# A change to a kernel

A Trainium2 kernel in Tile. Each change is traced through the code before it is run; then its result is given, and at the end why.

## The inputs

From the reference program:

~~~python
kernel_name = 'mk_gnn_preln_d1_gnn_r8_bad59f'
def setup_inputs(seed: int=0):
    np.random.seed(seed)
    _w = jnp.asarray
    def _rec_inputs():
        import jax
        import jax.numpy as jnp
        _gk = jax.random.key(seed)
        x = -0.0003713 + 1 * jax.random.normal(jax.random.fold_in(_gk, 1), (12500, 256), jnp.float32)
        src = jax.random.randint(jax.random.fold_in(_gk, 2), (200000,), 0, 12500, jnp.int32)
        dst = jnp.minimum((12500 * jax.random.uniform(jax.random.fold_in(_gk, 3), (200000,)) ** 2.0).astype(jnp.int32), 99999)
        _o = jnp.argsort(dst, stable=True)
        src = src[_o]
        dst = dst[_o]
        return (x, src, dst)
    x, src, dst = _rec_inputs()
    def _L0_gnn_setup():
        import jax, jax.numpy as jnp
        import numpy as np
        N, HID, HEADS = (6250, 256, 8)
        D = HID // HEADS
        E = 100000
        def _gnn_layer(x, edge_index, Wq, bq, Wk, bk, Wv, bv, Wskip, bskip, gamma, beta):
            n = x.shape[0]
            src, dst = (edge_index[0], edge_index[1])
            q = (x @ Wq + bq).reshape(n, HEADS, D)
            k = (x @ Wk + bk).reshape(n, HEADS, D)
            v = (x @ Wv + bv).reshape(n, HEADS, D)
            logits = jnp.einsum('ehd,ehd->eh', q[dst], k[src]) / jnp.sqrt(jnp.float32(D))
            seg_max = jax.ops.segment_max(logits, dst, num_segments=n)
            expv = jnp.exp(logits - seg_max[dst])
            denom = jax.ops.segment_sum(expv, dst, num_segments=n)
            attn = expv / denom[dst]
            agg = jax.ops.segment_sum(attn[:, :, None] * v[src], dst, num_segments=n)
            out = agg.reshape(n, HID) + (x @ Wskip + bskip)
            h = jax.nn.gelu(out, approximate=False)
            y = x + h
            mu = jnp.mean(y, axis=-1, keepdims=True)
            var = jnp.var(y, axis=-1, keepdims=True)
            return (y - mu) / jnp.sqrt(var + 1e-05) * gamma + beta
        key = jax.random.key(seed)
        ks = jax.random.split(key, 12)
        s = 0.02
        x = jax.random.normal(ks[0], (N, HID), dtype=jnp.float32)
        edge_index = jax.random.randint(ks[1], (2, E), 0, N, dtype=jnp.int64)
        Wq = jax.random.normal(ks[2], (HID, HID), dtype=jnp.float32) * s
        bq = jnp.zeros((HID,), dtype=jnp.float32)
        Wk = jax.random.normal(ks[3], (HID, HID), dtype=jnp.float32) * s
        bk = jnp.zeros((HID,), dtype=jnp.float32)
        Wv = jax.random.normal(ks[4], (HID, HID), dtype=jnp.float32) * s
        bv = jnp.zeros((HID,), dtype=jnp.float32)
        Wskip = jax.random.normal(ks[5], (HID, HID), dtype=jnp.float32) * s
        bskip = jnp.zeros((HID,), dtype=jnp.float32)
        gamma = jnp.ones((HID,), dtype=jnp.float32)
        beta = jnp.zeros((HID,), dtype=jnp.float32)
        return {'x': x, 'edge_index': edge_index, 'Wq': Wq, 'bq': bq, 'Wk': Wk, 'bk': bk, 'Wv': Wv, 'bv': bv, 'Wskip': Wskip, 'bskip': bskip, 'gamma': gamma, 'beta': beta}
    _L0_gnn_all = _L0_gnn_setup()
    _L0_gnn_in = {k: v for k, v in _L0_gnn_all.items() if k in ('Wq', 'bq', 'Wk', 'bk', 'Wv', 'bv', 'Wskip', 'bskip', 'gamma', 'beta')}
    del _L0_gnn_all
    return {'x': x, 'src': src, 'dst': dst, 'L0_gnn_Wq': _L0_gnn_in['Wq'], 'L0_gnn_bq': _L0_gnn_in['bq'], 'L0_gnn_Wk': _L0_gnn_in['Wk'], 'L0_gnn_bk': _L0_gnn_in['bk'], 'L0_gnn_Wv': _L0_gnn_in['Wv'], 'L0_gnn_bv': _L0_gnn_in['bv'], 'L0_gnn_Wskip': _L0_gnn_in['Wskip'], 'L0_gnn_bskip': _L0_gnn_in['bskip'], 'L0_gnn_gamma': _L0_gnn_in['gamma'], 'L0_gnn_beta': _L0_gnn_in['beta']}
~~~

## The kernel

This version passes the check below. Parts that the changes do not touch are left out, as marked.

~~~python
import math
from contextlib import ExitStack
import concourse.bass as bass
import concourse.tile as tile
from concourse import mybir
from concourse._compat import with_exitstack
from concourse.bass import ds
from concourse.masks import make_identity
F32 = mybir.dt.float32
BF16 = mybir.dt.bfloat16
I32 = mybir.dt.int32
AF = mybir.ActivationFunctionType
# ... lines 13 to 17 left out
P = 128
HEADS = 8
# ... lines 20 to 22 left out
S = 8
K = 3
CH = K * P
# ... lines 26 to 39 left out
def gnn_kernel(ctx: ExitStack, tc: tile.TileContext, x, src, dst, Wq, bq, Wk, bk, Wv, bv,
               Wskip, bskip, gamma, beta, out):
    nc = tc.nc
    N, HID = x.shape
    E = src.shape[0]
    D = HID // HEADS
    KC = HID // P
    SUMS = HEADS * (D + 1)
    KV = 2 * HID
    NBLK = N // P + 1
    NP = NBLK * P
    NB = next(n for n in (7, 6, 5, 4, 3, 2, 1) if NBLK % n == 0)
# ... lines 52 to 70 left out
    def weights(t, w):
        return nc.sync.dma_start(t, w.rearrange("(c p) n -> p c n", p=P))
# ... lines 73 to 98 left out
    def transposed(pool, psum, h):
        ps = psum.tile([P, KC, P], F32, name="ps_t")
        for c in range(KC):
            nc.tensor.transpose(ps[:, c, :], h[:, c * P:(c + 1) * P], ident)
        hT = pool.tile([P, KC, P], F32, name="hT")
# ... lines 104 to 114 left out
    def project(between):
# ... lines 116 to 123 left out
        with tc.tile_pool(name="proj_c", bufs=1) as cpool, \
                tc.tile_pool(name="proj", bufs=2) as pool, \
                tc.tile_pool(name="proj_ps", bufs=2, space=PSUM) as psum:
            def load(b0, n):
                xt = pool.tile([P, 6, HID], F32, name="x_in", bufs=3)[:, :n, :]
# ... lines 129 to 146 left out
            def prepare(g):
# ... lines 148 to 151 left out
                xt = x_in[g]
# ... lines 153 to 174 left out
            for g, (b0, n) in enumerate(zip(starts, sizes)):
# ... lines 176 to 197 left out
                for b in range(n):
                    hT, turned = transposed(pool, psum, h[:, b, :])
# ... lines 200 to 211 left out
    def queries(q_tab):
        with tc.tile_pool(name="qry", bufs=2) as pool, \
                tc.tile_pool(name="qry_ps", bufs=2, space=PSUM) as psum:
            for b in range(NBLK):
                h = pool.tile([P, HID], F32, name="h_q")
                nc.sync.dma_start(h, h_tab[b * P:(b + 1) * P, :])
                hT, _ = transposed(pool, psum, h)
# ... lines 219 to 226 left out
    def finish(pool, psum, n, xt, sums, weights, h, b_s, bet, o):
# ... lines 228 to 233 left out
        for b in range(n):
            hT, _ = transposed(pool, psum, h[:, b, :])
# ... lines 236 to 253 left out
    NST = -(-(LEN + LEN // 128) // (CH - 1))
    KL = next(n for n in range(1, K + 1)
# ... lines 256 to 263 left out
    idx = pl.tile([P, S, K, NST], I32, name="idx")
# ... lines 265 to 271 left out
    with tc.tile_pool(name="pln", bufs=1) as pool, tc.tile_pool(name="pln_e", bufs=1) as ep, \
            tc.tile_pool(name="pln_ps", bufs=1, space=PSUM) as psum:
        at = []
# ... lines 275 to 281 left out
    with tc.If(fits > 0) as branch:
        table = dram.tile([S, NT, SUMS], F32, name="table")
# ... lines 284 to 286 left out
    with branch.Else():
        gtab = dram.tile([NP + P, SUMS + HEADS], F32, name="gtab")
# ... lines 289 to 291 left out
        with tc.tile_pool(name="gfin", bufs=2) as pool, \
                tc.tile_pool(name="gfin_c", bufs=1) as cpool, \
                tc.tile_pool(name="gfin_ps", bufs=2, space=PSUM) as psum:
# ... lines 295 to 298 left out
            for b0 in range(0, NBLK, NB):
                xt = pool.tile([P, NB, HID], F32, name="x_f")
                sums = pool.tile([P, NB, SUMS], F32, name="sums")
# ... lines 302 to 304 left out
                if blocks < NB:
                    nc.vector.memset(xt[:, blocks, :], 0.0)
                if blocks:
                    nc.sync.dma_start(xt[:, :blocks, :], x[b0 * P:(b0 + blocks) * P, :]
                                      .rearrange("(b p) d -> p b d", p=P))
                if blocks < NB and N % P:
                    nc.sync.dma_start(xt[:N % P, blocks, :], x[(b0 + blocks) * P:, :])
                for t, tab, w in ((sums, gtab, SUMS), (h, h_tab, HID)):
                    nc.sync.dma_start(t, tab[b0 * P:(b0 + NB) * P, :w]
                                      .rearrange("(b p) d -> p b d", p=P))
                s4 = sums.rearrange("p b (h d) -> p b h d", h=HEADS)
                finish(pool, psum, NB, xt, s4[:, :, :, :D], s4[:, :, :, D], h, b_s, bet, o)
# ... lines 317 to 344 left out
def early_rows(tc, pool, psum, src, n, NST, ident, late):
# ... lines 346 to 348 left out
    nc.sync.dma_start(rows_i, bass.AP(tensor=src.tensor,
                                      offset=src.offset + EARLY * STEP + (K - 1) * P - 1,
# ... lines 351 to 353 left out
    ps = psum.tile([P, K, NST], F32, name="ps_i")
    late(nc.tensor.transpose(ps[:, 0, :n], rows_f, ident[:n, :n]))
    at = pool.tile([P, n], I32, name="rows_at")
    nc.vector.tensor_copy(at, ps[:, 0, :n])
    return at
def gather_early(nc, pool, x, at, x_early):
    n, _, HID = x_early.shape
# ... lines 361 to 371 left out
def make_plan(tc, pool, ep, psum, src, dst, N, LEN, NST, SLACK, NT, dram, ident, flag, idx, d0_row,
              slot_row, e_tab, pen_tab, products, early):
# ... lines 374 to 397 left out
    gathers = early()
# ... lines 399 to 421 left out
    step = pool.tile([NST, 1], F32, name="step")
    nc.gpsimd.iota(step, pattern=[[0, 1]], base=0, channel_multiplier=STEP,
                   allow_small_or_imprecise_dtypes=True)
    at = pool.tile([NST, S], F32, name="at_f")
# ... lines 426 to 441 left out
    for s in range(S):
        ps = psum.tile([P, K, NST], F32, name="ps_i")
        for j in range(K):
# ... lines 445 to 458 left out
    turn = pool.tile([NST, S], F32, name="turn")
    nc.vector.tensor_tensor(turn, df[:, :, CH - 1], last, op=OP.min)
    nc.vector.tensor_sub(turn, turn, d0)
# ... lines 462 to 466 left out
    line = pool.tile([1, 2, S], F32, name="line")
# ... lines 468 to 498 left out
    nc.vector.tensor_scalar(full, done, float(P), None, op0=OP.is_ge)
# ... lines 500 to 550 left out
    ps = psum.tile([1, 3, P], F32, name="ps_w")
# ... lines 552 to 566 left out
    slot = pool.tile([NST, CH], F32, name="slot_n")
    nc.gpsimd.iota(slot, pattern=[[1, CH]], base=0, channel_multiplier=0,
                   allow_small_or_imprecise_dtypes=True)
# ... lines 570 to 586 left out
    pen = pool.tile([NST, S, CH + 1], F32, name="pen", tag="sch")
    nc.vector.memset(pen[:, :, 0:1], -BIG)
    nc.vector.memset(pen[:, :, CH:], -BIG)
    nc.vector.tensor_tensor(pen[:, :, 1:CH], dl[:, :, 1:], dl[:, :, :CH - 1], op=OP.is_equal)
    nc.vector.tensor_scalar(pen[:, :, 1:CH], pen[:, :, 1:CH], BIG, -BIG, op0=OP.mult,
                            op1=OP.add)
    for i in range(2):
        nc.gpsimd.dma_start(pen_tab[:, i], pen)
# ... lines 595 to 602 left out
    row(5, lambda t: nc.vector.tensor_tensor(t, dl, turn[:, :, None].to_broadcast([NST, S, CH]),
# ... lines 604 to 613 left out
    ps = psum.tile([2, P], F32, name="ps_w")
# ... lines 615 to 687 left out
def walk_streams(tc, N, HID, NST, KL, many, ident, idx, d0_row, slot_row, near, near_n, e_tab, pen_tab, h_tab,
# ... lines 689 to 691 left out
    KV = kv_tab.shape[1]
    SUMS = HID + HEADS
    D = HID // HEADS
    SH = S * HEADS
    KC = HID // P
# ... lines 697 to 700 left out
    def keep(ins):
        before = latest.get(ins.ins.engine)
        if before is not None:
            tc.add_manual_dep(ins.ins, before, mybir.DependencyInfo(
                mybir.DependencyClass.NoSync, mybir.DependencyReason.DATA), reason="kept order")
        latest[ins.ins.engine] = ins.ins.name
        return ins
    def loaded(a, most):
        return nc.values_load_multi_w_load_instructions(
            a, engines=[SP], min_val=0, max_val=most,
            skip_runtime_bounds_check_because=IN_RANGE)[1]
    class Pair:
        own, depth = "", 2
        def __init__(self, pool, m, ps_h, ps_o, keep):
            self.pool, self.m, self.ps_h, self.ps_o, self.keep = pool, m, ps_h, ps_o, keep
        def places(self):
# ... lines 717 to 726 stand in the diff
            rows = loaded(slot_row[0:1, self.m, 2:4], S * NT - P)
            for b, (node, row) in enumerate(zip(nodes, rows)):
                self.keep(nc.sync.dma_start(self.sums[:, b, :], tab[ds(row, P), :]))
                self.keep(nc.sync.dma_start(self.x[:, b, :], x[ds(node, P), :]))
                self.keep(nc.sync.dma_start(self.h[:, b, :], h_tab[ds(node, P), :]))
        def divisors(self):
            self.den = self.pool.tile([P, 2, HEADS], F32, name="den")
            self.keep(nc.vector.tensor_scalar(self.den, self.sums[:, :, :HEADS], 1e-30, None,
                                              op0=OP.max))
            self.keep(nc.vector.reciprocal(self.den, self.den))
        def turn(self):
            ps = self.ps_h()
            for b in range(2):
# ... lines 740 to 746 stand in the diff
                self.o.rearrange("p b (h d) -> p b h d", h=HEADS),
                self.sums[:, :, HEADS:].rearrange("p b (h d) -> p b h d", h=HEADS),
                self.den[:, :, :, None].to_broadcast([P, 2, HEADS, D])))
        def skip(self):
            self.ps = self.ps_o()
            self.keep(nc.tensor.matmul(self.ps, one_row, b_s3, start=True, stop=False,
                                       skip_group_check=True))
            for b in range(2):
                for c in range(KC):
                    self.keep(nc.tensor.matmul(self.ps[:, b, :], self.hT[:, b, c, :], w_s[:, c, :],
                                               start=False, stop=False, skip_group_check=True))
# ... lines 758 to 763 left out
        def stats(self):
            self.keep(nc.vector.tensor_add(self.g, self.g, self.h))
            st = self.pool.tile([P, 2, 6], F32, name="st")
            self.mv = self.pool.tile([P, 2, 2], F32, name="mv" + self.own, bufs=self.depth)
            for b in range(2):
                self.keep(nc.vector.bn_stats(st[:, b, :], self.g[:, b, :]))
            for b in range(2):
                self.keep(nc.vector.bn_aggr(self.mv[:, b, :], st[:, b, :]))
        def root(self):
            self.rstd = self.pool.tile([P, 2], F32, name="rstd" + self.own, bufs=self.depth)
            self.keep(nc.scalar.activation(self.rstd, self.mv[:, :, 1], AF.Sqrt, bias=eps))
# ... lines 775 to 795 left out
        def store(self, b):
            if b == 0 and not self.own:
                self.nodes = loaded(slot_row[0:1, self.m, 0:2], N - P)
            self.keep(nc.sync.dma_start(out[ds(self.nodes[b], P), :], self.y[:, b, :]))
    class Last(Pair):
        own, depth = "_l", 4
        def __init__(self, pool, m, room, ps_h, ps_o, keep):
            Pair.__init__(self, pool, m, ps_h, ps_o, keep)
            self.room = room
        def places(self):
            room = self.room
            self.sums = room[:, :2 * SUMS].rearrange("p (b d) -> p b d", b=2)
            self.x = room[:, 2 * SUMS:2 * SUMS + 2 * HID].rearrange("p (b d) -> p b d", b=2)
            self.h = room[:, 2 * SUMS + 2 * HID:2 * SUMS + 4 * HID].rearrange(
                "p (b d) -> p b d", b=2)
            self.o = self.g = self.sums[:, :, HEADS:]
            self.y = self.x
        def fetch_rows(self):
            self.places()
            self.nodes = loaded(slot_row[0:1, self.m, 0:2], N - P)
            for b, node in enumerate(self.nodes):
                self.keep(nc.sync.dma_start(self.x[:, b, :], x[ds(node, P), :]))
                self.keep(nc.sync.dma_start(self.h[:, b, :], h_tab[ds(node, P), :]))
        def find_sums(self):
            self.rows = loaded(slot_row[0:1, self.m, 2:4], S * NT - P)
        def fetch_sums(self):
            for b, row in enumerate(self.rows):
                self.keep(nc.sync.dma_start(self.sums[:, b, :], tab[ds(row, P), :]))
    rest = []
    with ExitStack() as es:
# ... lines 826 to 828 left out
        gath = pool_of("gath", 6)
        early = pool_of("early", 3)
        hold = pool_of("hold", 2)
        hot = pool_of("hot", 2)
        work = pool_of("work", 2)
        fin = pool_of("fin", 2)
# ... lines 835 to 840 left out
        low0 = one.tile([SH, 1], F32, name="low0")
# ... lines 842 to 851 left out
        def table_of(function):
            keep(nc.scalar.activation(dummy[:, 1:2], dummy[:, 0:1], function))
        def tiles_of(c):
            return KL if c == NST - 1 else K
        step = [dict() for _ in range(NST + 3)]
        def where(s):
            return (0, NARROW[s], WNN) if s in NARROW else (s // 2 - 1, s % 2 * WN, WN)
        def prefetch(c):
            g = step[c]
            g["et"] = early.tile([6 * S, CH], BF16, name="et")
# ... lines 862 to 873 stand in the diff
        def turn_windows(c, part):
            g = step[c]
            tiles = (range(1), range(1, 3))[part]
            ps = hot_ps.tile([P, 2, KC, P], F32, name="ps_hot")[:, :len(tiles)]
            for b, i in enumerate(tiles):
                for k in range(KC):
                    keep(nc.tensor.transpose(ps[:, b, k, :], g["hw"][:, i, k * P:(k + 1) * P],
                                             ident))
            g["hwT"] = hold.tile([P, 2, KC, P], F32, name="hwT", bufs=1)[:, :len(tiles)]
            keep(nc.scalar.copy(g["hwT"], ps))
        def queries(c, part):
            g = step[c]
            if part == 0:
                g["qw"] = hold.tile([P, 3, HID], F32, name="qw")
# ... lines 888 to 892 left out
            for b in range(n):
                for k in range(KC):
                    keep(nc.tensor.matmul(ps[:, b, :], g["hwT"][:, b, k, :], w_q[:, k, :],
                                          start=False, stop=k == KC - 1, skip_group_check=True))
            keep(nc.scalar.copy(g["qw"][:, tiles, :], ps))
        def gather(c, j):
            t = gath.tile([P, S, KV], F32, name="kv")
            for s in range(1 if is_early(c) and j == K - 1 else 0, S):
# ... lines 901 to 903 left out
            step[c].setdefault("kv", []).append(t)
        def gather_next(c, j):
            if c + 2 < NST and j < tiles_of(c + 2):
                gather(c + 2, j)
        def is_early(c):
            return EARLY <= c < NST - 1
        def early_fetch(c):
            if is_early(c):
                step[c]["xe"] = hold.tile([P, HID], F32, name="xe")
                keep(nc.sync.dma_start(step[c]["xe"], x_early[c - EARLY]))
        def early_stats(c):
            g = step[c]
            st = hold.tile([P, 6], F32, name="st_e")
            g["mv"] = hold.tile([P, 2], F32, name="mv_e")
            g["rs"] = hold.tile([P, 2], F32, name="rs_e")
            keep(nc.vector.bn_stats(st, g["xe"]))
            keep(nc.vector.bn_aggr(g["mv"], st))
        def early_root(c):
            g = step[c]
            keep(nc.scalar.activation(g["rs"][:, 0:1], g["mv"][:, 1:2], AF.Sqrt, bias=eps))
        def early_normal(c):
            g = step[c]
            keep(nc.vector.reciprocal(g["rs"][:, 0:1], g["rs"][:, 0:1]))
            keep(nc.vector.scalar_tensor_tensor(g["rs"][:, 1:2], g["mv"][:, 0:1], -1.0,
                                                g["rs"][:, 0:1], op0=OP.mult, op1=OP.mult))
            keep(nc.scalar.activation(g["xe"], g["xe"], AF.Relu, scale=g["rs"][:, 0:1],
                                      bias=g["rs"][:, 1:2]))
        def early_turn(c):
            g = step[c]
            ps = hot_ps.tile([P, 2, KC, P], F32, name="ps_hot")[:, 0]
            for k in range(KC):
                keep(nc.tensor.transpose(ps[:, k, :], g["xe"][:, k * P:(k + 1) * P], ident))
            g["xT"] = hold.tile([P, KC, P], F32, name="xT_e", bufs=1)
            keep(nc.scalar.copy(g["xT"], ps))
        def early_project(c):
            g = step[c]
            ps = hot_ps.tile([P, 2 * HID], F32, name="ps_hot")
            keep(nc.tensor.matmul(ps, one_row, b_kv3.rearrange("o b d -> o (b d)"), start=True,
                                  stop=False, skip_group_check=True))
            for k in range(KC):
                keep(nc.tensor.matmul(ps, g["xT"][:, k, :], w_kv[:, k, :], start=False,
                                      stop=k == KC - 1, skip_group_check=True))
            keep(nc.scalar.copy(g["kv"][K - 1][:, 0, :], ps))
# ... lines 947 to 954 left out
        def hot_n(c, j):
            n = near_n.shape[1]
            if j == 0:
                step[c]["to_n"] = hot.tile([P, K, n], F32, name="to_n", bufs=1)
            ps = hot_ps.tile([P, S * WN], F32, name="ps_hot")[:, :n]
            keep(nc.tensor.matmul(ps, step[c]["et"][:, j * P:(j + 1) * P], near_n, start=True,
                                  stop=True))
            keep(nc.scalar.activation(step[c]["to_n"][:, j, :], ps, AF.Relu, scale=-1.0,
                                      bias=ones))
        def spread(c, j, half):
            g = step[c]
            ps = qe_ps.tile([P, 2, 2, HID], F32, name="ps_qe")
            for a in range(2):
                for b in range(2):
                    r = slice(b * WN, (b + 1) * WN)
                    keep(nc.tensor.matmul(ps[:, b, a, :],
                                          g["to_e"][r, 2 * half + a, j * P:(j + 1) * P],
                                          g["qw"][r, (half + a) * half, :], start=True, stop=True))
            g["qe", half] = ps
        def times(c, j, half):
            g = step[c]
            k = g["kv"][j][:, 4 * half:4 * half + 4, :HID].rearrange("p (a b) d -> p a b d", a=2)
            keep(nc.vector.tensor_tensor(k, g["qe", half].rearrange("p b a d -> p a b d"), k,
                                         op=OP.mult))
        def total(c, j):
            g = step[c]
            if j == 0:
                g["L"] = work.tile([P, K, SH], F32, name="L")
            keep(nc.vector.tensor_reduce(g["L"][:, j, :].rearrange("p (s h) -> p s h", s=S),
                                         g["kv"][j][:, :, :HID].rearrange(
                                             "p s (h d) -> p s h d", h=HEADS),
                                         AX.X, OP.add))
        def turn(c, j):
            g = step[c]
            if j == 0:
                g["xt"] = xt_ps.tile([P, 512], F32, name="ps_x")
            keep(nc.tensor.transpose(g["xt"][:SH, j * P:(j + 1) * P], g["L"][:, j, :], ident))
            if j == 0:
                keep(nc.scalar.copy(g["xt"][:SH, 0:1],
                                    low0 if c == 0 else step[c - 1]["M"][:, CH - 1:]))
        def maxima(c):
            g = step[c]
            n = tiles_of(c) * P
            X, R, pen = g["xt"][:SH, :n], g["xt"][SH:, :n], g["pen"]
            M = g["M"] = work.tile([SH, CH], F32, name="M")[:, :n]
            W = g["W"] = work.tile([SH, CH], F32, name="W", bufs=1)[:, :n]
            keep(nc.vector.tensor_tensor_scan(R, pen[:SH, :n], X, -BIG, op0=OP.add, op1=OP.max))
            keep(nc.vector.tensor_tensor_scan(mirrored(M, 0, n), mirrored(pen[SH:, :], 1, n),
                                              mirrored(R, 0, n), -BIG, op0=OP.add, op1=OP.max))
            keep(nc.vector.tensor_tensor(W, X, M, op=OP.subtract))
# ... lines 1005 to 1018 stand in the diff
                                    g["w"][:, j, :].rearrange("p (s h) -> p s h", s=S)))
        def weigh(c, j):
            g = step[c]
            t = g["vw"][j]
            wj = g["w"][:, j, :].rearrange("p (s h) -> p s h", s=S)
            keep(nc.vector.tensor_tensor(
                t[:, :, HEADS:].rearrange("p s (h d) -> p s h d", h=HEADS),
                wj[:, :, :, None].to_broadcast([P, S, HEADS, D]),
                g["kv"][j][:, :, HID:].rearrange("p s (h d) -> p s h d", h=HEADS), op=OP.mult))
            if j == 0:
                keep(nc.vector.tensor_tensor(t[:, :, :HEADS], wj, wden[c % 2], op=OP.mult))
        def add_up(c, i, tiles=range(K)):
            g = step[c]
            streams = [s for s in range(S) if where(s)[0] == i]
            if tiles[0] == 0:
                g["ps", i] = (hot_ps.tile([P, 2 * HID], F32, name="ps_hot")
                              if i == 1 or i == 2 and c > NST - 3 else
                              ag_ps.tile([P, 2 * HID], F32, name="ps_a"))[:, :SUMS]
            ps = g["ps", i]
            for j in tiles:
                for s in streams:
                    _, at, w = where(s)
                    keep(nc.tensor.matmul(ps[at:at + w, :],
                                          g["to_n"][:, j, i * P + at:i * P + at + w],
                                          g["vw"][j][:, s, :], start=j == 0,
                                          stop=j == tiles_of(c) - 1, skip_group_check=True))
            if tiles[-1] < tiles_of(c) - 1:
                return
            if i == 0:
                g["sums"] = work.tile([P, 3, SUMS], F32, name="sums_w", bufs=1)
                g["nodes"] = nodes(c)
            keep(nc.scalar.copy(g["sums"][:, i, :], ps))
            if c + 1 < NST:
                for s in streams:
                    at = where(s)[1]
                    keep(nc.scalar.copy(step[c + 1]["kv"][0][0:1, s, HID - HEADS:],
                                        ps[at:at + 1, :]))
            for s in streams:
                _, at, w = where(s)
                keep(nc.sync.dma_start(table[s, ds(g["nodes"][s], USED[w]), :],
                                       g["sums"][at + 1:at + 1 + USED[w], i, :]))
        due = {}
        for m in range(NPAIR):
            due.setdefault(min(NST, FIN_FIRST + m * FIN_RATE // 32), []).append(m)
        assert all(len(ms) == 1 for c, ms in due.items() if c < NST)
        rest = due.get(NST - 1, []) + due.get(NST, [])
        extra = [m for m in rest if m >= SURE]
        rest = [m for m in rest if m < SURE]
        prefetch(0)
# ... lines 1068 to 1089 stand in the diff
            hot_e(1, i)
        for j in range(K - 1):
            for half in range(2):
                times(0, j, half)
                spread(0, j + 1, half)
            total(0, j)
            if j == 0:
                nc.vector.memset(step[0]["kv"][0][0:1, :, HID - HEADS:], 0.0)
            turn(0, j)
        assert len(rest) <= 4
        lasts, banks = [], {}
        def room(i):
            if i % 2 == 0:
                room.tile = gath.tile([P, S, KV], F32, name="kv").rearrange("p s d -> p (s d)")
            half = S * KV // 2
            return room.tile[:, i % 2 * half:i % 2 * half + half]
# ... lines 1106 to 1111 left out
        def last(i):
            if i < len(rest):
                lasts.append(Last(fin, rest[i], room(i),
                                  lambda: hot_ps.tile([P, 2, KC, P], F32, name="ps_hot"),
                                  bank(i), keep))
                lasts[i].fetch_rows()
        pair = before = None
        for c in range(NST - 1):
            pair_next = None
            if c in due:
                pair_next = Pair(fin, due[c][0],
                                 lambda: hot_ps.tile([P, 2, KC, P], F32, name="ps_hot"),
# ... lines 1124 to 1146 stand in the diff
                pair.turn()
                pair.divisors()
# ... lines 1149 to 1168 stand in the diff
                before.store(1)
            if c == NST - 2:
                for i in range(4):
                    last(i)
            if pair:
                pair.add()
            if c + 2 < NST:
# ... lines 1176 to 1227 stand in the diff
        c = NST - 1
        for j in range(tiles_of(c)):
            if tiles_of(c) == K and j < 2:
                times(c, K - 1, j)
            hot_n(c, j)
            if tiles_of(c) == K and j == 1:
                total(c, K - 1)
        if tiles_of(c) == K:
            turn(c, K - 1)
        maxima(c)
        if pair:
            table_of(AF.Gelu)
            pair.divisors()
            pair.divide()
        if before:
            before.factors()
        turn_back(c)
        weights(c)
        weigh(c, 0)
        if pair:
            pair.add()
            pair.gelu()
        if before:
            before.normal()
            before.shifted()
        for p in lasts[:1]:
            p.turn()
        for j in range(1, tiles_of(c) - 1):
            weigh(c, j)
        for i in range(3):
            add_up(c, i, range(tiles_of(c) - 1))
        weigh(c, tiles_of(c) - 1)
        for p in lasts:
            p.find_sums()
        for i in range(3):
            add_up(c, i, range(tiles_of(c) - 1, tiles_of(c)))
        for p in lasts[:1]:
            p.skip()
        if before:
            before.scale()
        for p in lasts:
            p.fetch_sums()
        if pair:
            pair.stats()
            pair.root()
            pair.factors()
            pair.normal()
            pair.shifted()
            pair.scale()
            table_of(AF.Gelu)
        for p in lasts[1:]:
            p.turn()
            p.skip()
        for p in (before, pair):
            if p:
                p.store(0)
                p.store(1)
# ... lines 1285 to 1289 left out
        table_of(AF.Sqrt)
        for i in range(len(lasts) + 2):
            if i < len(lasts):
                lasts[i].stats()
                lasts[i].root()
# ... lines 1295 to 1298 left out
            if i > 1:
                lasts[i - 2].scale()
                lasts[i - 2].store(0)
                lasts[i - 2].store(1)
        if extra:
            with tc.If(many > 0):
                for m in extra:
                    p = Pair(fin, m, lambda: hot_ps.tile([P, 2, KC, P], F32, name="ps_hot"),
                             lambda: ag_ps.tile([P, 2 * HID], F32, name="ps_a").rearrange(
                                 "p (b d) -> p b d", b=2), lambda ins: ins)
                    for stage in (p.fetch, p.turn, p.skip, p.divisors, p.divide, p.add, p.gelu,
                                  p.stats, p.root, p.factors, p.normal, p.shifted, p.scale):
                        stage()
                    for b in range(2):
                        p.store(b)
def walk_partitions(tc, src, dst, N, NP, HID, ident, flag, q_tab, kv_tab, table, dram):
    nc = tc.nc
    E = src.shape[0]
    KV = kv_tab.shape[1]
    D = HID // HEADS
    SUMS = HID + HEADS
    ROW = SUMS + HEADS
    T = 8
# ... lines 1322 to 1325 left out
    SC = HEADS * (T + 1)
    sorted_d = dram.tile([P * C, 2], I32, name="sorted_d")
    walk = ExitStack()
    edge = walk.enter_context(tc.tile_pool(name="edge", bufs=1))
    dst_i = load_edges(nc, edge, dst, E, C, N, "dst_g")
    src_i = load_edges(nc, edge, src, E, C, 0, "src_g")
    with tc.tile_pool(name="zero", bufs=1) as pool:
# ... lines 1333 to 1339 left out
        nc.vector.memset(first0[:, :SUMS], 0.0)
        nc.vector.memset(first0[:, SUMS:], -BIG)
# ... lines 1342 to 1345 left out
    same = edge.tile([P, C], F32, name="same")
    slot = edge.tile([P, C], I32, name="slot")
# ... lines 1348 to 1364 left out
    PEN = []
    for i in range(2):
        pen = edge.tile([P, SC + 1], F32, name=f"pen{i}")
        nc.vector.memset(pen, -BIG)
        PEN.append(pen)
    gath = walk.enter_context(tc.tile_pool(name="gath", bufs=3))
    acc = walk.enter_context(tc.tile_pool(name="acc", bufs=4))
    small = walk.enter_context(tc.tile_pool(name="small", bufs=3))
# ... lines 1373 to 1387 left out
    for c in range(NCHUNK):
# ... lines 1389 to 1391 left out
        X = small.tile([P, HEADS, T + 1], F32, name="X")
        if c:
            nc.scalar.copy(X[:, :, 0], prev_m[:, :, T])
# ... lines 1395 to 1399 left out
        pen = PEN[c % 2]
        nc.scalar.activation(
            pen[:, :SC].rearrange("p (h t) -> p h t", h=HEADS)[:, :, 1:],
            same[:, None, c * T:(c + 1) * T].to_broadcast([P, HEADS, T]), AF.Copy,
            scale=BIG, bias=-BIG)
        R = small.tile([P, HEADS, T + 1], F32, name="R")
        M = small.tile([P, HEADS, T + 1], F32, name="M")
        nc.vector.tensor_tensor_scan(R.rearrange("p h t -> p (h t)"), pen[:, :SC],
                                     X.rearrange("p h t -> p (h t)"), -BIG,
                                     op0=OP.add, op1=OP.max)
        nc.vector.tensor_tensor_scan(mirrored(M, 0, SC), mirrored(pen, 1, SC), mirrored(R, 0, SC),
                                     -BIG, op0=OP.add, op1=OP.max)
        W = small.tile([P, HEADS, T + 1], F32, name="W")
        nc.vector.tensor_sub(W, X, M)
        nc.scalar.activation(W, W, AF.Exp)
        A = acc.tile([P, T + 1, ROW], F32, name="A")
        if c:
            nc.vector.tensor_mul(heads(A[:, 0, :SUMS]), heads(prev_a[:, T, :SUMS]),
                                 W[:, :, 0:1].to_broadcast([P, HEADS, D + 1]))
        else:
            nc.vector.memset(A[:, 0, :SUMS], 0.0)
        a4 = A[:, 1:, :SUMS].rearrange("p t (h d) -> p t h d", h=HEADS)
        w3 = W[:, :, 1:].rearrange("p h t -> p t h")
# ... lines 1423 to 1425 left out
        nc.scalar.copy(a4[:, :, :, D], w3)
        nc.scalar.copy(A[:, 1:, SUMS:], M[:, :, 1:].rearrange("p h t -> p t h"))
        for j in range(T):
            t = c * T + j
            nc.vector.scalar_tensor_tensor(A[:, j + 1, :SUMS], A[:, j, :SUMS], same[:, t:t + 1],
                                           A[:, j + 1, :SUMS], op0=OP.mult, op1=OP.add)
# ... lines 1432 to 1440 left out
    with tc.tile_pool(name="mrg", bufs=1) as pool, \
            tc.tile_pool(name="mrg_ps", bufs=1, space=PSUM) as psum:
# ... lines 1443 to 1451 left out
        ps = psum.tile([P, 2, P], F32, name="ps_lab")
# ... lines 1453 to 1458 left out
        pen = pool.tile([P, 2, 2, P], F32, name="mpen")
        nc.vector.tensor_scalar(pen, eq, BIG, -BIG, op0=OP.mult, op1=OP.add)
        best = pool.tile([P, 2, 2, HEADS], F32, name="best")
        wide = pool.tile([P, HEADS, P], F32, name="wide")
        for j in range(2):
            mT = psum.tile([P, HEADS, P], F32, name="ps_m")
            for h in range(HEADS):
                nc.tensor.transpose(mT[:, h, :],
                                    part[j][:, SUMS + h:SUMS + h + 1].to_broadcast([P, P]), ident)
            for i in range(2):
                nc.vector.tensor_tensor(wide, mT, pen[:, i, j, None, :].to_broadcast([P, HEADS, P]),
# ... lines 1470 to 1472 left out
        scaled = pool.tile([P, 2, SUMS], F32, name="scaled")
        for i in range(2):
            nc.vector.tensor_max(fac[:, i], best[:, i, 0], best[:, i, 1])
            nc.vector.tensor_sub(fac[:, i], part[i][:, SUMS:], fac[:, i])
        nc.scalar.activation(fac, fac, AF.Exp)
        for i in range(2):
            nc.vector.tensor_mul(heads(scaled[:, i]), heads(part[i][:, :SUMS]),
                                 fac[:, i, :, None].to_broadcast([P, HEADS, D + 1]))
        tri = pool.tile([P, 2, P], F32, name="tri")
        step = pool.tile([P, P], F32, name="step")
        nc.gpsimd.iota(step, pattern=[[-1, P]], base=0, channel_multiplier=1,
                       allow_small_or_imprecise_dtypes=True)
# ... lines 1485 to 1487 left out
        before = pool.tile([P, 2, P], F32, name="before")
        for i in range(2):
            nc.vector.tensor_mul(before[:, 0], eq[:, i, 0], tri[:, i])
            nc.vector.tensor_mul(before[:, 1], eq[:, i, 1], tri[:, 0])
            nc.vector.tensor_reduce(prior[:, i:i + 1], before, AX.XY, OP.max)
# ... lines 1493 to 1496 left out
        for i in range(2):
            ps = psum.tile([P, SUMS], F32, name=f"ps_sum{i}")
# ... lines 1499 to 1501 left out
            nc.vector.tensor_copy(row[:, :SUMS], ps)
            nc.vector.memset(row[:, SUMS:], 0.0)
# ... lines 1504 to 1508 left out
def sort_edges(tc, src_i, dst_i, sorted_d, ident, nblk):
    nc = tc.nc
    C = dst_i.shape[1]
    with tc.tile_pool(name="srt", bufs=1) as one, tc.tile_pool(name="srt2", bufs=2) as two, \
            tc.tile_pool(name="srt_ps", bufs=1, space=PSUM) as psum:
# ... lines 1514 to 1516 left out
        step = one.tile([P, P], F32, name="s_step")
        nc.gpsimd.iota(step, pattern=[[1, P]], base=0, channel_multiplier=-1,
                       allow_small_or_imprecise_dtypes=True)
        above = one.tile([P, P], F32, name="above")
        below = one.tile([P, P], F32, name="below")
        nc.vector.tensor_scalar(above, step, 0.0, None, op0=OP.is_gt)
        nc.vector.tensor_scalar(below, step, 0.0, None, op0=OP.is_lt)
# ... lines 1524 to 1547 left out
        with tc.For_i(0, C, 1) as i:
            _, _, ps = one_hot(i)
# ... lines 1550 to 1552 left out
        nc.tensor.matmul(ps_a, above, base, start=True, stop=True)
# ... lines 1554 to 1560 left out
        with tc.For_i(0, C, 1) as i:
# ... lines 1562 to 1568 left out
            nc.scalar.copy(hlT, ps_t[:, 0, :])
# ... lines 1570 to 1578 left out
            at = two.tile([P, 1], I32, name="at")
            nc.vector.tensor_add(at, pos[:, 0:1], pos[:, 1:2])
            nc.vector.tensor_add(base, base, ps)
            pair = two.tile([P, 2], I32, name="pair")
            nc.vector.tensor_copy(pair[:, 0:1], src_i[:, ds(i, 1)])
            nc.vector.tensor_copy(pair[:, 1:2], dst_i[:, ds(i, 1)])
            nc.gpsimd.indirect_dma_start(
                out=sorted_d[:, :], out_offset=bass.IndirectOffsetOnAxis(ap=at[:, :1], axis=0),
                in_=pair, in_offset=None)
# ... lines 1588 to 1612 left out
~~~

## The check

Each version is built for the chip and then run in the instruction-level simulator with its race detector on. The run must end, and the outputs must be finite and agree with the reference within bounds. A version can fail by a data race, a semaphore race, a deadlock, NaN or inf, wrong values, a read of memory that it has not written, or a refusal by the build. The simulator fills memory that was never written with NaN and refuses most reads of bytes that still belong to an earlier tile. Tile gives a tile its slot at its first write; tiles of one tag take their slots in the order in which the code first writes them, while other ready work may be reordered; a deadlock over slots is found when the kernel is built. The race detector takes semaphore waits and drains, with what follows from them, as order. Queue order serves between TensorE's matmuls and transposes, except in the row-tile case below; on another engine it does not order a compute instruction's write after an earlier compute instruction's read, whatever the distance. It also counts as data races, when nothing orders them, two engines on one PSUM bank and 32-partition quadrant, reads included; two matmuls from different row tiles of one tiling mode into one bank and quadrant; and two Pool instructions in which different Q7 cores both read or both write the same 16 partitions, the cores being counted from each operand's start partition. A wait on an engine's compute instruction covers its earlier compute instructions. Most reads of SBUF or PSUM bytes last written under another tensor's name are refused, padding included.

## Change 1, to the kernel above

~~~diff
--- before.py
+++ after.py
@@ -717,10 +717,10 @@
             self.sums = self.pool.tile([P, 2, SUMS], F32, name="sums")
             self.x = self.pool.tile([P, 2, HID], F32, name="x_f")
             self.h = self.pool.tile([P, 2, HID], F32, name="h")
-            self.o = self.pool.tile([P, 2, HID], F32, name="o")
+            self.o = self.pool.tile([P, 2, HID], F32, name="o", bufs=1)
             self.g = self.sums.rearrange("p b d -> p (b d)")[:, :2 * HID].rearrange(
                 "p (b d) -> p b d", b=2)
-            self.y = self.o
+            self.y = self.x
         def fetch(self):
             self.places()
             nodes = loaded(slot_row[0:1, self.m, 0:2], N - P)
@@ -740,7 +740,7 @@
                 for c in range(KC):
                     self.keep(nc.tensor.transpose(ps[:, b, c, :], self.h[:, b, c * P:(c + 1) * P],
                                                   ident))
-            self.hT = self.pool.tile([P, 2, KC, P], F32, name="hT")
+            self.hT = self.pool.tile([P, 2, KC, P], F32, name="hT", bufs=1)
             self.keep(nc.scalar.copy(self.hT, ps))
         def divide(self):
             self.keep(nc.vector.tensor_mul(
@@ -862,12 +862,12 @@
             keep(nc.sync.dma_start(g["et"], e_tab[c]))
         def penalties(c):
             g = step[c]
-            g["pen"] = early.tile([P, CH + 1], F32, name="pen", bufs=2)
+            g["pen"] = early.tile([P, CH + 1], F32, name="pen", bufs=1)
             keep(nc.sync.dma_start(g["pen"], bass.AP(
                 tensor=pen_tab.tensor, offset=pen_tab.offset + c * 2 * S * (CH + 1),
                 ap=[[CH + 1, 2 * S], [0, HEADS], [1, CH + 1]])))
         def windows(c):
-            hw = step[c]["hw"] = hold.tile([P, 3, HID], F32, name="hw")
+            hw = step[c]["hw"] = hold.tile([P, 3, HID], F32, name="hw", bufs=1)
             for s, node in enumerate(nodes(c)):
                 i, at, w = where(s)
                 keep(nc.sync.dma_start(hw[at:at + w, i, :], h_tab[ds(node, w), :]))
@@ -1005,14 +1005,16 @@
             keep(nc.scalar.activation(W, W, AF.Exp))
         def turn_back(c):
             g = step[c]
-            g["w"] = g["xt"][:, :K * SH].rearrange("p (k n) -> p k n", k=K)
-            for j in range(tiles_of(c)):
-                keep(nc.tensor.transpose(g["w"][:, j, :], g["W"][:, j * P:(j + 1) * P],
+            n = tiles_of(c)
+            ps = g["xt"][:, :K * SH].rearrange("p (k n) -> p k n", k=K)
+            for j in range(n):
+                keep(nc.tensor.transpose(ps[:, j, :], g["W"][:, j * P:(j + 1) * P],
                                          ident[:SH, :SH]))
+            g["w"] = work.tile([P, K, SH], F32, name="w", bufs=1)
+            keep(nc.scalar.copy(g["w"][:, :n, :], ps[:, :n, :]))
         def weights(c):
             g = step[c]
-            g["vw"] = [work.tile([P, S, SUMS], F32, name="vw", bufs=K - 1) for _ in range(K - 1)]
-            g["vw"] += [t[:, :, HID - HEADS:] for t in g["kv"][K - 1:]]
+            g["vw"] = [work.tile([P, S, SUMS], F32, name="vw", bufs=K) for _ in range(K)]
             keep(nc.scalar.copy(wden[c % 2][0:1], g["kv"][0][0:1, :, HID - HEADS:HID]))
             for j in range(1, tiles_of(c)):
                 keep(nc.scalar.copy(g["vw"][j][:, :, :HEADS],
@@ -1068,22 +1070,18 @@
         penalties(0)
         windows(0)
         prefetch(1)
-        penalties(1)
         for c in range(2):
             for j in range(tiles_of(c)):
                 gather(c, j)
-            if c == 0:
-                windows(1)
-                prefetch(2)
-        early_fetch(2)
         for i in range(S // 2):
             hot_e(0, i)
         for c in range(2):
             for part in range(2):
                 turn_windows(c, part)
                 queries(c, part)
+            windows(c + 1)
+            prefetch(2) if c == 0 else early_fetch(2)
             if c == 0:
-                windows(2)
                 for half in range(2):
                     spread(0, 0, half)
         for i in range(S // 2):
@@ -1124,23 +1122,33 @@
                                  lambda: ag_ps.tile([P, 2 * HID], F32, name="ps_a").rearrange(
                                      "p (b d) -> p b d", b=2),
                                  keep)
-            if c + 3 < NST:
-                windows(c + 3)
-            if is_early(c + 1):
-                early_normal(c + 1)
+            for half in range(2):
+                times(c, K - 1, half)
+                spread(c + 1, 0, half)
+            total(c, K - 1)
+            turn(c, K - 1)
+            if c:
+                weigh(c - 1, K - 1)
+                gather_next(c - 1, K - 1)
             if before:
                 before.factors()
                 before.normal()
-            for half in range(2):
-                times(c, K - 1, half)
-                spread(c + 1, 0, half)
-                hot_n(c, half)
-            total(c, K - 1)
-            hot_n(c, 2)
+            if is_early(c + 1):
+                early_normal(c + 1)
+            if c + 2 < NST:
+                turn_windows(c + 2, 0)
+            if c:
+                add_up(c - 1, 0, range(K - 1, K))
+                add_up(c - 1, 1)
+            maxima(c)
+            if c:
+                add_up(c - 1, 2)
+            turn_back(c)
+            for j in range(K):
+                hot_n(c, j)
+            weights(c)
             if before:
                 before.shifted()
-            turn(c, K - 1)
-            if before:
                 before.scale()
                 before.store(0)
             if pair:
@@ -1149,20 +1157,15 @@
                 pair.skip()
             if is_early(c + 1):
                 early_turn(c + 1)
-            if c + 2 < NST:
-                turn_windows(c + 2, 0)
-            maxima(c)
-            turn_back(c)
-            weights(c)
             for half in range(2):
                 times(c + 1, 0, half)
                 spread(c + 1, 1, half)
             total(c + 1, 0)
+            weigh(c, 0)
+            gather_next(c, 0)
             if pair:
                 table_of(AF.Gelu)
                 pair.divide()
-            weigh(c, 0)
-            gather_next(c, 0)
             if pair_next:
                 pair_next.fetch()
             if before:
@@ -1176,52 +1179,50 @@
                 queries(c + 2, 0)
             if pair:
                 pair.gelu()
-            if is_early(c + 1):
-                early_project(c + 1)
+            turn(c + 1, 0)
             if c + 2 < NST:
                 turn_windows(c + 2, 1)
                 hot_e(c + 2, 0)
                 queries(c + 2, 1)
                 for i in range(1, S // 2):
                     hot_e(c + 2, i)
-            weigh(c, 1)
-            gather_next(c, 1)
-            add_up(c, 0, range(K - 1))
-            weigh(c, 2)
-            if pair or is_early(c + 2):
-                table_of(AF.Sqrt)
-            add_up(c, 0, range(K - 1, K))
-            if c + 2 < NST:
-                penalties(c + 2)
-            if c + 3 < NST:
-                prefetch(c + 3)
-            early_fetch(c + 3)
-            add_up(c, 1)
-            turn(c + 1, 0)
-            add_up(c, 2)
-            gather_next(c, 2)
-            if c == NST - 2 and pair_next:
-                pair_next.turn()
-                pair_next.skip()
-            if is_early(c + 2):
-                early_stats(c + 2)
-            if pair:
-                pair.stats()
-            if is_early(c + 2):
-                early_root(c + 2)
-            if pair:
-                pair.root()
-            if pair or is_early(c + 2):
-                table_of(AF.Exp)
+            if is_early(c + 1):
+                early_project(c + 1)
             for half in range(2):
                 times(c + 1, 1, half)
                 if tiles_of(c + 1) == K:
                     spread(c + 1, K - 1, half)
             total(c + 1, 1)
-            if tiles_of(c + 1) < K:
-                turn(c + 1, 1)
-            if tiles_of(c + 1) == K:
-                turn(c + 1, 1)
+            turn(c + 1, 1)
+            weigh(c, 1)
+            gather_next(c, 1)
+            add_up(c, 0, range(K - 1))
+            penalties(c + 1)
+            if c + 3 < NST:
+                prefetch(c + 3)
+                windows(c + 3)
+            early_fetch(c + 3)
+            if c == NST - 2:
+                weigh(c, K - 1)
+                add_up(c, 0, range(K - 1, K))
+                add_up(c, 1)
+                if pair_next:
+                    pair_next.turn()
+                    pair_next.skip()
+            if pair or is_early(c + 2):
+                table_of(AF.Sqrt)
+            if pair:
+                pair.stats()
+            if is_early(c + 2):
+                early_stats(c + 2)
+            if pair:
+                pair.root()
+            if is_early(c + 2):
+                early_root(c + 2)
+            if pair or is_early(c + 2):
+                table_of(AF.Exp)
+            if c == NST - 2:
+                add_up(c, 2)
             before, pair = pair, pair_next
             if c > 1:
                 step[c - 2] = None
~~~

### Trace

1. The hunks in order.
 - `places`: `o` drops to one slot, and `self.y` moves from `self.o` to `self.x` (tag `x_f`).
 - `turn`: `hT` drops to one slot.
 - `penalties`, `windows`: `pen` and `hw` drop to one slot each.
 - `turn_back`: a new SBUF tile `w` is copied out of `xt`. `weights`: three `vw` slots replace two plus the tail of `kv[K-1]`.
 - Prologue: `penalties(1)` is gone, and `windows`, `prefetch(2)` and `early_fetch(2)` move.
 - Loop head: the last `weigh` and the `add_up`s of step c-1 now run in loop c, and `hot_n` moves behind them.
 - Loop middle: `weigh(c, 0)` moves before `table_of(AF.Gelu)`.
 - Loop tail: `turn(c + 1, 0)`, `penalties(c + 1)`, `windows(c + 3)`, the statistics and an NST-2 branch are placed anew.

2. Is `pen` with one slot overwritten early? `penalties(0)` feeds `maxima(0)`. Loop 0 issues `penalties(1)` after `maxima(0)`, a middle loop c issues `penalties(c+1)` after `maxima(c)`, and loop NST-2 issues it for NST-1. Each step gets its own load, and the previous reader stands earlier in the code.

3. `hw` with one slot: `windows(0)`, both `turn_windows(0, part)`, `windows(1)`, both parts of 1, `windows(2)`. In loop c, `turn_windows(c + 2, 0)` and `(c + 2, 1)` precede `windows(c + 3)`. There is one live tile throughout.

4. `et` has three slots. `prefetch(c + 3)` needs the slot of `et(c)`, whose last reader `hot_n(c, j)` stands earlier in loop c. `to_n` has one slot: its readers, the `add_up(c - 1, ...)` calls, finish with `add_up(c - 1, 2)`, which is before `hot_n(c, 0)`.

5. `w` and `vw`: `w(c)` is written in `turn_back(c)` after `weigh(c - 1, K - 1)`, so one slot is enough. `weights(c)` first writes `vw[1]` and `vw[2]`, and `weigh(c, 0)` then writes `vw[0]`. All three older tiles were last read by `add_up(c - 1, 2)`, before `weights(c)`. The copy out of `ps` is ScalarE reading PSUM and writing SBUF in fp32, which the PSUM page of the Trainium skill allows. Only `[:n]` is copied and only those tiles are read.

6. Does the carry still arrive in time? `add_up(c - 1, i)` copies into `step[c]["kv"][0]` row 0 from column `HID - HEADS`. `total(c, 0)` read those columns in loop c-1, and `weights(c)` reads the carry after `add_up(c - 1, 2)`. For c = NST-2 the tail branch runs `weigh(c, K - 1)` and all three `add_up`s before step NST-1. The values are intact.

7. `kv` has six slots. `gather_next(c - 1, K - 1)` follows `weigh(c - 1, K - 1)`, with (c,0..2) and (c+1,0..1) live: five, so it fits. `early_project(c + 1)` finds `kv[K-1]` because that gather now stands earlier in the same loop. In loop NST-2 the second `room` tile waits for `weigh(c, 0)`. Everything DVE, PE and ACT do before that `weigh` uses loads issued before `last(i)`. The wait ends.

8. PSUM: `add_up(c, 0, range(K - 1))` holds its `ps_a` into loop c+1. The next user in code order there is `add_up(c-1, 2)` of that loop, after the closing part of i = 0, and then `pair.skip()`. At NST-2, `pair_next.skip()` comes after i = 0 closes, and i = 2 uses `ps_hot`. No crossing hold appears, though the pool sizes are on lines left out.

9. Space: `vw` adds 8·264·4 = 8448 bytes and `w` adds 768. The savings are 2048 (`o`), 2048 (`hT`), 1568 (`pen`) and 3072 (`hw`). Net growth is about 480 bytes, and the total cannot be formed from the printed lines.

10. Does `self.y = self.x` suit the arithmetic? `Last` already sets `self.y = self.x` and inherits `normal`, `shifted` and `scale`, so computing into `x` is supported. `o` with one slot is written in `divide` and, no longer being `y`, need not survive until the store.

11. How long does `x_f` now live? `fin = pool_of("fin", 2)` gives it two slots. Take pairs m, m+1, m+2 due in loops c, c+1, c+2.
 - Loop c: `pair_next.fetch()` writes x(m), slot 0.
 - Loop c+1: m is `pair`; the fetch writes x(m+1), slot 1.
 - Loop c+2: m is `before`, m+1 is `pair`, and m+2 is `pair_next`. The code order is `before.scale()`, `before.store(0)`, ..., `pair_next.fetch()`, and then, at the end of the diff's hunk and the next printed line, `if before:` / `before.store(1)`.

 The fetch needs a third `x_f` while x(m) still has a reader ahead, because `store` reads `self.y[:, b, :]`, now `self.x`.

12. Can `before.store(1)` run first? Both are `nc.sync.dma_start` through `keep`, and `keep` adds a manual dependency of each instruction on the previous kept one of that engine. So `store(1)` cannot be placed ahead of the fetch of x(m+2). The fetch waits for the release of x(m), the release waits for `store(1)`, and `store(1)` waits for the fetch: a cycle. Before the change `y` was `o`, whose third tile is first written in `divide` one loop later, after `store(1)`, while x(m)'s compute readers ended by `before.scale()`.

13. Do three consecutive due loops occur? `due` uses `FIN_FIRST + m * FIN_RATE // 32`; the constants are on lines left out. There are 12500 rows in pairs of 128, about 49 pairs. NST = ceil((25000 + 195) / 383) = 66 if LEN is E/S. The assert allows one pair per loop, and at most four below `SURE` are left for the end. Unless `SURE` leaves many to `extra`, some forty pairs in fewer than 65 loops means an average gap under 1.5, so two adjacent gaps of one must appear.

14. Do `sums` and `h` show the same trouble? `h` is last used in `stats`, a loop earlier. `sums` carries `g`, apparently done by `before.scale()`, before the fetch. Only `x_f` closes a cycle.

15. Weighing: the reordered steps of the walk hold up, and space is tight but undecided. The `x_f` cycle does not depend on timing, because the printed `keep` chain fixes it. A slot deadlock found when the kernel is built is the forecast. The remaining doubt is the hidden pair schedule and `pool_of`.

Verdict before the run: it deadlocks (chance of passing: 13 in 100).

### Result

The version deadlocked.

~~~text
DeadlockException: Deadlock detected!
Tile x_f_6543 (needed by I-6557, InstDMACopy from kernel.py::730) is waiting for a slot of tag 'x_f' (without tag= or offset=, a tile's tag is its name) of pool 'fin' (bufs=2); all of that tag's slots are held by x_f_5832, x_f_6173.
Tile kv_6886 (needed by I-6889, InstDMACopy from kernel.py::901) is waiting for a slot of tag 'kv' (without tag= or offset=, a tile's tag is its name) of pool 'gath' (bufs=6); all of that tag's slots are held by kv_6145, kv_6251, kv_6349, kv_6515, kv_6622, kv_6720.
If the tiles on a line above must be live at the same time, raise bufs= for their tag or give some of them another tag.
  line 1610, in kernel: with _tile.TileContext(nc) as tc:
~~~

## Trying a fix

Steps 11 and 12 found this. `x_f_6543` is the third `x_f`, and `before.store(1)`, behind its fetch, still reads one of the two held slots. `kv_6886` follows: the stalled SP chain withholds later `penalties`, so its six slots stay held. The repair must put that last read before the fetch.

~~~diff
--- before.py
+++ after.py
@@ -1167,8 +1167,8 @@
                 table_of(AF.Gelu)
                 pair.divide()
+            if before:
+                before.store(1)
             if pair_next:
                 pair_next.fetch()
-            if before:
-                before.store(1)
             if c == NST - 2:
                 for i in range(4):
~~~

With `store(1)` ahead of `pair_next.fetch()`, the oldest `x_f` has all its readers earlier on the SP chain, so two slots serve three adjacent pairs. `self.y = self.x` and the single slot of `o` stay, and no space is added. With SP moving, `pen` arrives and the `kv` slots should free. The remaining risk is a race or slot fault in the reordered walk that the first deadlock hid. Chance of passing: 76 in 100.

The patched version passed the check.

The run confirms that storing first frees the `x_f` slot, and that no second fault stood behind the deadlock in the check; the patched version was not run on a chip. The swap cures the fault and keeps every line of the change. Where three due loops are adjacent, the `x_f` load of the newest pair waits for `before.store(1)`; elsewhere the swap only sets the order in which SP issues them. Two sentences of the try are too strong. Of the readers of the oldest `x_f`, only the two stores stand on the SP chain; its compute uses are on other engines, and the stores wait for the last of them. Nor is the swap the only repair that breaks this cycle: a third `x_f` slot would too, for 2048 bytes more per partition, if the space holds them. That `kv_6886` followed through the late `penalties` is read from the code, though its wait is gone too.

## Why change 1 failed

The deciding rule is the code's `keep` together with the check's slot rule: a tile of a full tag waits for the last use of an older one, and that use must not stand behind it on the same engine's kept chain. Before the change `self.y = self.o` protected these lines, since the store did not read `x_f`.

On a chip. The build stops while the instructions are being ordered, so no program exists and nothing reaches a chip.

The trace in hindsight. The forecast was right. Steps 11 and 12 decided it. Step 13 is loose in "some forty pairs": by its own count of about 49 pairs, less four, 45 are left, whose 44 gaps over at most 64 loop steps average at most 1.45 and force two adjacent gaps of one, but exactly forty pairs have 39 gaps, which may average up to 1.64 and force nothing. The schedule constants and `SURE` are left out, so that step was partly a guess; the result settles that a third `x_f` was needed while two were held. Step 8 left the pool sizes open, and step 9 the space total. The patched version keeps these buffer sizes and passes.

To carry over. When an output is aliased onto a loaded tile, check that its last store stands before the fetch that reuses the slot, and whether a forced order on the same engine keeps the store from moving ahead.
